# A change to a kernel

A Trainium2 kernel in raw Bass. Each change is traced through the code before it is run; then its result is given, and at the end why.

## The inputs

The reference program's inputs, by name, type and shape:

~~~text
x: float32 [1, 48, 128, 128]
L0_conv_qkv_w: float32 [144, 48]
L0_conv_dw_w: float32 [144, 1, 3, 3]
L0_conv_proj_w: float32 [48, 48]
L0_conv_temperature: float32 [1, 1, 1]
L1_conv_w_in: float32 [288, 48]
L1_conv_w_dw: float32 [288, 1, 3, 3]
L1_conv_fft_mask: float32 [288, 1, 1, 8, 5]
L1_conv_w_out: float32 [48, 144]
L2_conv_A_log: float32 [192, 192]
L2_conv_D_param: float32 [192]
L2_conv_W_B: float32 [192, 192]
L2_conv_b_B: float32 [192]
L2_conv_W_C: float32 [192, 192]
L2_conv_b_C: float32 [192]
L2_conv_W_dt: float32 [192, 192]
L2_conv_b_dt: float32 [192]
L3_conv_w1_off: float32 [48, 48, 3, 3]
L3_conv_b1_off: float32 [48]
L3_conv_w2_off: float32 [4, 48, 1, 1]
L3_conv_b2_off: float32 [4]
L3_conv_w1_mod: float32 [48, 48, 3, 3]
L3_conv_b1_mod: float32 [48]
L3_conv_w2_mod: float32 [48, 48, 1, 1]
L3_conv_b2_mod: float32 [48]
~~~

## The kernel

This version passes the check below. Parts that the changes do not touch are left out, as marked.

~~~python
import numpy as np
from contextlib import ExitStack
import concourse.bass as bass
from concourse import mybir
F32 = mybir.dt.float32
BF16 = mybir.dt.bfloat16
F16 = mybir.dt.float16
I32 = mybir.dt.int32
U32 = mybir.dt.uint32
ALU = mybir.AluOpType
ACT = mybir.ActivationFunctionType
AX = mybir.AxisListType
ds = bass.ds
# ... lines 14 to 21 left out
BLK = 512
P = 128
# ... lines 24 to 26 left out
    def sb(self, name, shape, dt=F32):
        return self.ctx.enter_context(self.nc.sbuf_tensor(f"{self.tag}_{name}", shape, dt))
# ... lines 29 to 121 left out
def wait_past(eng, sem, value):
    if not isinstance(value, int) or value > 0:
        eng.wait_ge(sem, value)
# ... lines 125 to 130 left out
        rows = x_split[0:SPAN, ds((row0 + dy) * W, 4 * W)].rearrange("c (r w) -> c r w", w=W)
        o0, o1 = max(0, -dx), W - max(0, dx)
        for half in range(2):
# ... lines 134 to 145 left out
QUADS = KQUARTER // KT
UNITS = 2 * QUADS
# ... lines 148 to 165 left out
        ln = Names(nc, layer, "a")
# ... lines 167 to 194 left out
        scale = n.sb("scale", [P, 2 * C + 8])
# ... lines 196 to 199 left out
        loaded, proj_loaded, cleared, padded, prepared = (n.sem(s) for s in (
            "loaded", "proj_loaded", "cleared", "padded", "prepared"))
# ... lines 202 to 352 left out
def conv3x3_pair(nc, psum, w_split, x_split, x_pair, rows0, signal):
# ... lines 354 to 356 left out
    for k, (half, dy, dx, source) in enumerate(steps):
        o0, o1 = max(0, -dx), W - max(0, dx)
        for b, row0 in enumerate(rows0):
            ins = nc.tensor.matmul(out[b][:, :, o0:o1], w_split[half][:, 3 * (dy + 1) + dx + 1, :],
# ... lines 361 to 363 left out
def project_qkv(nc, image, norm, out_w, halves, values, x_split, x_pair, qk_split, v_split, ones, most):
    with ExitStack() as ctx:
# ... lines 366 to 369 left out
        unit = n.sb("unit", [SPAN, BLK])
# ... lines 371 to 378 left out
        cleared, x_high, lowered_dve, lowered_act, x_low = (n.sem(s) for s in (
            "cleared", "x_high", "lowered_dve", "lowered_act", "x_low"))
        qk_conv, v_conv, squared, norms, rooted, inverse, unit_ready, hi_ready, lo_ready = (n.sem(s) for s in (
# ... lines 382 to 514 left out
        def _(act):
            def split_high(k):
                nc.scalar.activation(x_split[LO, QUARTERS[k]], image[HI, QUARTERS[k]], ACT.Identity, bias=shift,
                                     scale=rstd).then_inc(x_high, 1)
            def lower(k):
                nc.scalar.activation(image[LO, QUARTERS[k]], image[HI, QUARTERS[k]], ACT.Identity, bias=shift,
                                     scale=rstd).then_inc(lowered_act, 1)
# ... lines 522 to 550 left out
def attend(nc, image, halves, values, out_scale, bound, temp, stats):
    with ExitStack() as ctx:
# ... lines 553 to 565 left out
        sums = n.ps("sums", [P, 2, BLK])
# ... lines 567 to 576 left out
        def load_rows(eng, dst, r, src, signal):
            p0 = r * GROUP
            eng.dma_start(dst[p0:p0 + GROUP, 0:CHUNKS - 1, :],
                          src[0:full].rearrange("(j p) q -> p j q", p=GROUP)).then_inc(signal, 16)
            eng.dma_start(dst[p0:p0 + tail, CHUNKS - 1, :], src[full:full + tail]).then_inc(signal, 16)
# ... lines 582 to 628 left out
        def _(pe):
            def score(n):
                b, g, slot = n // QUADS, n % QUADS, n // QUADS % 2
                if g == 0:
                    pe.wait_ge(q_loaded[slot], 128 * (b // 2 + 1))
# ... lines 634 to 645 left out
            def weigh_high(u):
                b, g, slot = u // UNITS, u % UNITS, u // UNITS % 2
# ... lines 648 to 655 left out
            def weigh_low(u):
                g, slot = u % UNITS, u // UNITS % 2
# ... lines 658 to 671 left out
        def _(act):
# ... lines 673 to 679 left out
            for u in range(ALL_UNITS):
                act.wait_ge(scores_ready, u + 1)
                wait_past(act, used, u + 1 - RING)
                nc.scalar.activation(prob[:, u % RING, :], scores[:, u % SLOTS_S, :], ACT.Exp, bias=bound[:, 0:1],
                                     scale=temp[:, 0:1]).then_inc(prob_ready, 1)
# ... lines 685 to 734 left out
PATCH = 8
HALF = PATCH // 2
# ... lines 737 to 740 left out
SLAB = PATCH + 2
# ... lines 742 to 750 left out
def patch_filter_layer(nc, image, gmean, norm, sems, ident, d, stats, kept_image, kept):
    with ExitStack() as ctx:
# ... lines 753 to 776 left out
        loaded, masks_loaded, dwa_loaded, cleared, made = (n.sem(s) for s in (
            "loaded", "masks_loaded", "dwa_loaded", "cleared", "made"))
        staged, turned, turned_copied, spectrum, spectrum_copied, mixed, masked, inverted, placed, halo = (
            n.sem(s) for s in ("staged", "turned", "turned_copied", "spectrum", "spectrum_copied", "mixed", "masked",
# ... lines 781 to 785 left out
        def load_masks(sp):
            for dst, src in ((mask[0:64, :], d["mask"]), (mask[64:P, :], d["mask"]), (mask2[0:64, :], d["mask_mirror"]),
                             (mask2[64:P, :], d["mask_mirror"])):
                sp.dma_start(dst, src).then_inc(masks_loaded, 16)
# ... lines 790 to 804 left out
        def make_diagonals(act):
            act.wait_ge(dwa_loaded, 16)
            for t in range(TAPS):
                nc.scalar.activation(diag[:, t, :], ident[:, :], ACT.Copy, scale=dwa[:, t:t + 1]).then_inc(made, 1)
# ... lines 809 to 836 left out
        def _(pe):
            def depthwise(k, ph, taps):
                for t in taps:
# ... lines 840 to 843 left out
                    for out, row0, nrow in ((ps_d, 0, HALF), (ps_m, HALF, PE_ROWS - HALF)):
                        src = slab_a[:, ph, t // 3 + row0:t // 3 + row0 + nrow, t % 3:t % 3 + W]
# ... lines 846 to 858 left out
            def transform(r, hf, ph, conv, out):
# ... lines 860 to 878 left out
                for t in range(4):
                    wait_past(pe, masked, q * 4 + max(0, t - 1))
                    nc.tensor.matmul(ps_y[:, t % 2, 0:MIX], spec[:, t, :], w_in[:, :], start=True,
                                     stop=True).then_inc(mixed, 1)
                for b, c0 in ((0, 0), (1, P)):
                    use = hf * 3 + b
                    wait_past(pe, placed, q * 3 + b - 1)
                    for t in range(4):
                        if b == 0:
                            pe.wait_ge(masked, q * 4 + t + 1)
# ... lines 889 to 921 left out
        def _(act):
            def stage(r, hf):
                q = r * 2 + hf
                wait_past(act, turned, q)
                src = image[HI, ds(r * (PATCH * W) + W, PATCH * W)].rearrange(
                    "c (y p x) -> c p y x", y=PATCH, x=PATCH)[:, 8 * hf:8 * hf + 8]
                dst = staged_x.rearrange("c (p y x) -> c p y x", y=PATCH, x=PATCH)
                nc.scalar.activation(dst, src, ACT.Identity, bias=norm[HI, 1:2], scale=norm[HI, 0:1]).then_inc(staged, 1)
# ... lines 930 to 940 left out
            def place(r, hf, ph, b):
# ... lines 942 to 945 left out
                if b < 2:
                    slab = (slab_a, slab_b)[b]
                    dst = slab[:, ph, 2:SLAB, columns].rearrange("c y (p x) -> c y p x", x=PATCH)
                    src = ps_i[:, use % 2, :].rearrange("c (p y x) -> c y p x", y=PATCH, x=PATCH)
                else:
                    dst = slab_c[:, ph, 2:HALF + 2, columns].rearrange("c y (p x) -> c y p x", x=PATCH)
                    src = ps_i[0:SPAN, use % 2, 0:BLK // 2].rearrange("c (p y x) -> c y p x", y=HALF, x=PATCH)
                nc.scalar.copy(dst, src).then_inc(placed, 1)
# ... lines 954 to 1023 left out
        def _(dve):
            def tap(sem, acc, slab, w, k, t, ph, row0, nrow):
                if t > 0:
                    dve.wait_ge(sem, k * TAPS + t)
                src = slab[:, ph, row0 + t // 3:row0 + t // 3 + nrow, t % 3:t % 3 + W]
                out = acc[:, ph, 0:nrow, :]
                if t == 0:
                    ins = nc.vector.tensor_scalar(out, src, w[:, t:t + 1], None, ALU.mult)
                else:
                    ins = nc.vector.scalar_tensor_tensor(out=out, in0=src, scalar=w[:, t:t + 1], in1=out,
                                                         op0=ALU.mult, op1=ALU.add)
                ins.then_inc(sem, 1)
# ... lines 1036 to 1067 left out
            def count(j):
                dve.wait_ge(added, j + 2)
                nc.vector.bn_stats(stats[HI, ds(j, 1), :].rearrange("c a b -> c (a b)"),
                                   image[HI, ds(j * BLK + W, BLK)]).then_inc(counted, 1)
            def mix(r, hf):
                q = r * 2 + hf
                for t in range(4):
# ... lines 1075 to 1077 left out
                    nc.vector.tensor_tensor(ym[:, t, :], ps_y[:, t % 2, 0:MIX], mask[:, :], ALU.mult).then_inc(masked, 1)
# ... lines 1079 to 1129 left out
D = C * WIN * WIN
D1 = D - P
NT = H // WIN
L = NT * NT
HALF_D = D // 2
GD = 6
NG = D // GD
CH = 1024
# ... lines 1138 to 1145 stand in the diff
SIGMOID_1 = float(1.0 / (1.0 + np.exp(-1.0)))
def scan_layer(nc, image, gmean, norm, sems, ident, d, stats, kept_image, kept):
    parts = nc.dram_tensor("parts", [D, 2, 3, L], BF16, kind="Internal").ap()
    y_rows = nc.dram_tensor("y_rows", [D, L], F32, kind="Internal").ap()
# ... lines 1150 to 1156 stand in the diff
    return y_rows, skip_rows, kept_image, returned
def project_tokens(nc, image, gmean, norm, sems, d, b_c, parts, skip_rows, kept, stats):
    with ExitStack() as ctx:
        n = Names(nc, ctx, "t")
        w_bc = n.sb("w_bc", [SPAN, WIN, 4, P])
        w_dt = n.sb("w_dt", [SPAN, WIN, D])
        w_u = n.sb("w_u", [SPAN, WIN, D])
        bias_bc = n.sb("bias_bc", [P, 4])
# ... lines 1165 to 1169 left out
        first = n.sb("first", [HALF_D, 2, BLK])
# ... lines 1171 to 1173 left out
        both = n.sb("both", [HALF_D, 2, BLK])
        rest = n.sb("rest", [HALF_D, 2, 2, BLK])
        part = n.sb("part", [HALF_D, 2, 3, 2, BLK], BF16)
        names = ("loaded", "cleared", "paired_dve", "paired_act", "dt_ready", "u_ready", "bc_ready", "bc_copied",
                 "absolute", "exponential", "logarithm", "softened", "positive", "softplus", "delta_u", "skipped",
                 "split", "low_split", "skip_stored", "part_stored0", "part_stored1")
        (loaded, cleared, paired_dve, paired_act, dt_ready, u_ready, bc_ready, bc_copied,
         absolute, exponential, logarithm, softened, positive, softplus, delta_u, skipped,
         split, low_split, skip_stored, part_stored0, part_stored1) = (n.sem(s) for s in names)
        part_stored = [part_stored0, part_stored1]
        nblk = L // BLK
        nload = 9
        def load_weights(sp):
            for dst, src in ((bias_bc[:, :], d["b_bc"]), (bias_dt[:, :], d["b_dt"]), (skip_w[:, :], d["skip"])):
                sp.dma_start(dst, src).then_inc(loaded, 16)
            sp.wait_ge(cleared, 3)
            for dst, src in ((w_bc, d["w_bc"]), (w_dt, d["w_dt"]), (w_u, d["w_pick"])):
                for rows, places in ((LO, slice(0, WIN)), (HI, slice(WIN, 2 * WIN))):
                    sp.dma_start(dst[rows], src[:, places]).then_inc(loaded, 16)
            sp.wait_ge(kept, 16 * 2 * NPR)
            sp.wait_ge(loaded, 16 * nload)
# ... lines 1195 to 1203 stand in the diff
            pool.wait_ge(cleared, 7)
        group_norm(nc, "gn2", image, gmean, norm, sems, False, beside_sync=load_weights, beside_pool=clear,
                   stats_ready=stats)
        ps_b = n.ps("ps_b", [P, 4, BLK])
        ps_dt = n.ps("ps_dt", [HALF_D, 2, BLK])
        ps_u = n.ps("ps_u", [HALF_D, 2, BLK])
        block = ctx.enter_context(nc.Block())
# ... lines 1211 to 1214 left out
        def _(sp):
            def tokens(i):
                for half in range(2):
                    rows = slice(half * HALF_D, (half + 1) * HALF_D)
                    sp.wait_ge(skipped, i * 2 + half + 1)
                    sp.nop(nofuse=True)
                    sp.dma_start(skip_rows[rows, ds(i * BLK, BLK)], skip[:, :]).then_inc(skip_stored, 16)
                    for k in range(3):
                        if k < 2:
                            sp.wait_ge(split, i * 6 + half * 3 + (1, 3)[k])
# ... lines 1225 to 1227 left out
                        sp.dma_start(parts[rows, :, k, ds(i * BLK, BLK)], part[:, half, k, :, :]).then_inc(
# ... lines 1229 to 1235 left out
        def _(pool):
            def low_parts(i):
                for half in range(2):
                    nlow = i * 4 + half * 2
                    pool.wait_ge(split, i * 6 + half * 3 + 3)
# ... lines 1241 to 1248 left out
        def _(pe):
            def project(out, w, i):
                for b in range(WIN):
                    rows = image[0:SPAN, ds(i * (16 * W) + W, 16 * W)].rearrange(
# ... lines 1253 to 1256 left out
            def deltas(i, first=False):
                for half in range(2):
# ... lines 1259 to 1261 left out
                    f = slice(half * HALF_D, (half + 1) * HALF_D)
                    project(ps_dt[:, half, :], lambda b: w_dt[:, b, f], i).then_inc(dt_ready, 1)
            def inputs(i, first=False):
                for half in range(2):
                    if not first:
                        pe.wait_ge(skipped, (i - 1) * 2 + half + 1)
                    pe.nop(nofuse=True)
                    f = slice(half * HALF_D, (half + 1) * HALF_D)
                    project(ps_u[:, half, :], lambda b: w_u[:, b, f], i).then_inc(u_ready, 1)
# ... lines 1271 to 1277 stand in the diff
            pe.wait_ge(paired_act, 1)
            deltas(0, True)
            stats(0, True)
            pe.wait_ge(paired_dve, 5)
            pe.wait_ge(paired_act, 3)
            deltas(1)
            inputs(0, True)
# ... lines 1285 to 1291 left out
        def _(act):
            def first_absolute(i):
                act.wait_ge(dt_ready, i * 2 + 2)
                wait_past(act, softened, i * 2)
                for half in range(2):
                    nc.scalar.activation(first[:, half, :], ps_dt[:, half, :], ACT.Abs,
                                         bias=bias_dt[:, half:half + 1]).then_inc(absolute, 1)
            def second_absolute(j):
                act.wait_ge(softened, j * 2 + 2)
                wait_past(act, softplus, j * 2)
                for half in range(2):
                    nc.scalar.activation(second[:, half, :], once[:, half, :], ACT.Abs,
                                         bias=bias_two[:, half:half + 1]).then_inc(absolute, 1)
            def exponentials(i, levels):
                for level, t in levels:
                    act.wait_ge(absolute, i * 4 + level * 2 + 2)
                    nc.scalar.activation(t[:, :, :], t[:, :, :], ACT.Exp, scale=-1.0).then_inc(exponential, 1)
            def logarithms(i, levels):
                for level, t in levels:
                    act.wait_ge(exponential, i * 2 + level + 1)
                    nc.scalar.activation(t[:, :, :], t[:, :, :], ACT.Ln, bias=1.0).then_inc(logarithm, 1)
            def copy_stats(i, ks):
# ... lines 1314 to 1326 stand in the diff
                first_absolute(i)
                exponentials(i, levels)
                copy_stats(i, (0, 1))
                logarithms(i, levels)
                copy_stats(i, (2, 3))
            act.sem_inc(absolute, 2)
            act.sem_inc(exponential, 1)
            act.sem_inc(logarithm, 1)
            for k in (0, 2, 3):
                nc.scalar.activation(rows_of(HI, k, 1), rows_of(HI, k, 1), ACT.Identity, bias=norm[HI, 1:2],
                                     scale=norm[HI, 0:1]).then_inc(paired_act, 1)
# ... lines 1338 to 1349 left out
        def _(dve):
# ... lines 1351 to 1363 left out
            def finish(j):
                for half in range(2):
# ... lines 1366 to 1369 left out
                    wait_past(dve, split, nsplit)
# ... lines 1371 to 1376 left out
                    nc.vector.tensor_scalar(skip[:, :], ps_u[:, half, :], skip_w[:, half:half + 1], SIGMOID_1,
# ... lines 1378 to 1380 left out
                    nc.vector.tensor_copy(part[:, half, 0, :, :], both[:, :, :]).then_inc(split, 1)
                    dve.wait_ge(split, nsplit + 1)
                    wait_past(dve, low_split, j * 4 + half * 2 - 2)
                    nc.vector.tensor_tensor(rest[:, half, :, :], both[:, :, :], part[:, half, 0, :, :],
                                            ALU.subtract).then_inc(split, 1)
                    dve.wait_ge(split, nsplit + 2)
                    nc.vector.tensor_copy(part[:, half, 1, :, :], rest[:, half, :, :]).then_inc(split, 1)
# ... lines 1388 to 1391 left out
            for k, part_k, a in ((1, LO, 0), (1, HI, 1), (2, LO, 0), (3, LO, 0)):
                pair(part_k, k, a)
# ... lines 1394 to 1399 left out
                soften(i)
                finish(i - 1)
                rectify(i)
            finish(nblk - 1)
def scan(nc, image, d, b_c, parts, y_rows, kept_image, returned):
    with ExitStack() as ctx:
        n = Names(nc, ctx, "h")
# ... lines 1407 to 1421 stand in the diff
        y = n.ps("y", [P, BLK])
        picked = n.ps("picked", [P, BLK])
# ... lines 1424 to 1432 stand in the diff
            def _(sp):
                for dst, src in ((decay[:, :], d["a_log"]), (spread_f, d["spread"]), (diagonal[:, :], d["diagonal"]),
                                 (pick[:, :], d["pick"])):
                    sp.dma_start(dst, src).then_inc(loaded, 16)
                sp.wait_ge(loaded, 64)
            @block.scalar
# ... lines 1439 to 1442 left out
            def _(dve):
# ... lines 1444 to 1446 left out
                nc.vector.memset(picked[:, :], 0.0).then_inc(negated, 1)
# ... lines 1448 to 1454 left out
        halves = [slice(h * BLK, (h + 1) * BLK) for h in range(CH // BLK)]
        @block.sync
        def _(sp):
            def load(g, c):
                wait_past(sp, delta_ready, g * STEPS + SLOTS * (c - 1))
                wait_past(sp, du_ready, g * STEPS + SLOTS * (c - 1))
                sp.nop(nofuse=True)
                src = parts[ds(g * GD, GD), :, :, c * CH:(c + 1) * CH].rearrange("f a p l -> (f a p) l")
                sp.dma_start(rows[0:ROWS_G, c % 2, :], src).then_inc(rows_loaded[c % 2], 16)
# ... lines 1464 to 1474 stand in the diff
                        load(g, c)
                    if c >= 2:
                        for half in range(2):
                            store(g, c - 2, half)
                    elif not first:
                        for half in range(2):
                            store(g - 1, NCH + c - 2, half)
            load(0, 0)
            load(0, 1)
            group(0, first=True)
            with sp.Fori(1, NG) as g:
                group(g)
            for c in range(NCH - 2, NCH):
# ... lines 1488 to 1494 stand in the diff
                s, c, slot = g * STEPS + k, k // SLOTS % NCH, k % SLOTS
                if slot == 0:
                    pe.wait_ge(rows_loaded[c % 2], (g * (NCH // 2) + k // SLOTS // 2 + 1) * 16)
                wait_past(pe, state_ready, s - 1)
                for cols in halves:
                    last = nc.tensor.matmul(keep[:, k % 2, cols], spread[:, 0, slot, :], rows[:, c % 2, cols],
                                            start=True, stop=True)
                last.then_inc(delta_ready, 1)
            def delta_u(g, k):
                s, c, slot = g * STEPS + k, k // SLOTS % NCH, k % SLOTS
                if slot == 0:
                    pe.wait_ge(rows_loaded[c % 2], (g * (NCH // 2) + k // SLOTS // 2 + 1) * 16)
                wait_past(pe, du_copied, s)
                for cols in halves:
# ... lines 1509 to 1561 stand in the diff
                s = g * STEPS + k
                act.wait_ge(du_ready, s + 1)
                wait_past(act, drive_ready, s - 2)
                nc.scalar.copy(du_sb[k % 3], du[:, :]).then_inc(du_copied, 1)
            def exponential(g, k):
                s = g * STEPS + k
                act.wait_ge(delta_ready, s + 1)
                nc.scalar.activation(keep[:, k % 2, :], keep[:, k % 2, :], ACT.Exp,
# ... lines 1570 to 1578 stand in the diff
                        copy_du(g, k + 2)
                    if not last or k + 1 < STEPS:
                        exponential(g, k + 1)
                    c, slot = k // SLOTS, k % SLOTS
                    if slot in (5, 8) and not (first and c == 0):
                        gy, cy = (g, c - 1) if c else (g - 1, NCH - 1)
                        copy_y(gy, cy, (slot - 5) // 3)
# ... lines 1586 to 1588 left out
            for g in range(NG):
                group(g, first=g == 0, last=g == NG - 1)
            act.wait_ge(state_ready, NG * STEPS)
            act.wait_ge(unit_ready, (NG * NCH - 1) * UNITS_Y)
            for k in range(2):
                px = slice(k * NPIX // 4, (k + 1) * NPIX // 4)
                act.dma_start(image[HI, W + px.start:W + px.stop], kept_image[:, px]).then_inc(returned[k], 16)
            for half in range(2):
                copy_y(NG - 1, NCH - 1, half)
        @block.vector
        def _(dve):
            def recur(g, k):
                s, c, slot = g * STEPS + k, k // SLOTS, k % SLOTS
                if slot == 0:
                    wait_past(dve, unit_ready, (g * NCH + c - 1) * UNITS_Y)
                dve.wait_ge(drive_ready, s + 1)
                dve.wait_ge(keep_ready, s + 1)
                initial = 0.0 if c == 0 else state[1 - c % 2][:, slot, CH - 1:CH]
                nc.vector.tensor_tensor_scan(out=state[c % 2][:, slot, :], data0=keep[:, k % 2, :],
# ... lines 1608 to 1624 stand in the diff
                    recur(g, k)
            for g in range(NG):
                group(g, first=g == 0)
            for slot in range(SLOTS):
                slot_extract(NG, 0, slot)
        @block.gpsimd
        def _(pool):
            def group(g):
                for k in range(STEPS):
                    s, c, slot = g * STEPS + k, k // SLOTS, k % SLOTS
                    pool.wait_ge(du_copied, s + 1)
                    wait_past(pool, state_ready, s - 2)
                    b = b_c[0 if slot < GD else 1]
                    nc.gpsimd.tensor_tensor(drive[k % 3], du_sb[k % 3], b[:, c * CH:(c + 1) * CH],
                                            ALU.mult).then_inc(drive_ready, 1)
            for g in range(NG):
# ... lines 1641 to 1662 left out
NTILE, PER = L // P, 4
NSUM = NTILE // PER
def box_layer(nc, image, gmean, norm, sems, ident, d, stats, out, y_rows, skip_rows, kept_image, returned):
    cells = nc.dram_tensor("cells", [NPIX, PAIR_ROW], F32, kind="Internal").ap()
    with ExitStack() as ctx:
# ... lines 1668 to 1674 left out
        b1 = n.sb("b1", [SPAN, 1])
# ... lines 1676 to 1682 left out
        columns, running, down = table_part[:, 0], table_part[:, 1], table_part[:, 2:4]
# ... lines 1684 to 1697 left out
        (cleared, loaded, absolute, made, summed, weights_made, rows_scaled, weights_split) = (n.sem(name) for name in (
            "cleared", "loaded", "absolute", "made", "summed", "weights_made", "rows_scaled", "weights_split"))
# ... lines 1700 to 1708 left out
        weighed, reduced, divided, turned, added, stored = (n.sem(name) for name in (
            "weighed", "reduced", "divided", "turned", "added", "stored"))
        pads = (slice(0, W), slice((1 + H) * W, (2 + H) * W))
        with ExitStack() as joining, nc.Block() as block:
# ... lines 1713 to 1726 left out
            def _(sp):
# ... lines 1728 to 1734 left out
                for dst, src in ((w1[:, :, LO], d["w1_off"]), (w1[:, :, HI], d["w1_mod"]), (b1[LO, :], d["b1_off"]),
# ... lines 1736 to 1739 left out
                    sp.dma_start(dst, src).then_inc(loaded, 16)
# ... lines 1741 to 1745 left out
            def _(pool):
# ... lines 1747 to 1752 left out
                def make(ins):
                    ins.then_inc(made, 1)
# ... lines 1755 to 1783 left out
            def _(pe):
                for k in range(NTILE):
# ... lines 1786 to 1790 left out
                    for place in range(4):
                        src = y_in[:, g % 2, k % PER, :].rearrange("p (c q) -> p q c", q=4)[:, place]
# ... lines 1793 to 1801 left out
            def _(dve):
# ... lines 1803 to 1808 left out
                for k in range(NTILE):
# ... lines 1810 to 1812 left out
                    for a in range(WIN):
                        px = image[HI, W + k * 4 * W:W + (k + 1) * 4 * W].rearrange(
                            "c (y a x b) -> c a y x b", a=WIN, b=WIN, x=NT)[:, a]
                        src = turned_y[:, k % 4, 2 * a:2 * a + 2, :].rearrange("c b (y x) -> c y x b", x=NT)
                        nc.vector.tensor_tensor(px, src, px, ALU.add).then_inc(y_added, 1)
# ... lines 1818 to 1830 left out
        def split_weights(pool):
            inv = row_scale[:, SPAN:2 * SPAN]
            nc.gpsimd.tensor_tensor(w1, w1, inv.unsqueeze(1).broadcast_to([C, 9, SPAN]), ALU.mult).then_inc(weights_made, 1)
# ... lines 1834 to 1848 left out
        def _(sp):
# ... lines 1850 to 1854 left out
            for i in range(NGROUP):
                sp.wait_ge(added, i + 1)
                sp.dma_start(out[:, i * BLK:(i + 1) * BLK], image[HI, i * BLK + W:(i + 1) * BLK + W]).then_inc(stored, 16)
            sp.wait_ge(stored, 16 * NGROUP)
# ... lines 1859 to 1943 left out
        def _(act):
            def split_high(k):
                nc.scalar.activation(x_split[LO, quarters[k]], image[HI, quarters[k]], ACT.Identity, bias=norm[HI, 1:2],
                                     scale=norm[HI, 0:1]).then_inc(x_high, 1)
            def lower(k):
                nc.scalar.activation(image[LO, quarters[k]], image[HI, quarters[k]], ACT.Identity, bias=norm[HI, 1:2],
                                     scale=norm[HI, 0:1]).then_inc(lower_act, 1)
            def activate(i):
                act.wait_ge(convolved, i + 1)
                wait_past(act, headed, i - 1)
                nc.scalar.activation(act1[:, i % 2, :], ps_c[:, i % 2, :], ACT.Gelu, bias=b1[:, 0:1],
                                     scale=back[:, 0:1]).then_inc(activated, 1)
# ... lines 1956 to 1969 left out
            for split in w_split:
                nc.scalar.copy(split[HI, :, :], split[LO, :, :]).then_inc(weights_split, 1)
# ... lines 1972 to 1994 left out
        def _(dve):
# ... lines 1996 to 2025 left out
            def row(y):
# ... lines 2027 to 2029 left out
                nc.vector.tensor_tensor(prod[:, :, :], got[:, s, :].rearrange("p (k c) -> p k c", c=C),
                                        weight[:, y, :].unsqueeze(2).broadcast_to([P, 16, C]), ALU.mult).then_inc(weighed, 1)
# ... lines 2032 to 2088 left out
class Boxes:
# ... lines 2090 to 2102 left out
        self.part = n.sb("x_part", [P, r, 2, 2, 2])
        self.area = n.sb("x_area", [P, H])
    def then(self, ins):
        self.count += 1
        ins.then_inc(self.step, 1)
# ... lines 2108 to 2112 left out
        rows = slice(y0, y1)
# ... lines 2114 to 2139 left out
    def weights(self, y0, y1):
        nc, then, r = self.nc, self.then, y1 - y0
        edge, pos, cell, fraction, part, size = (self.edge[:, 0:r], self.pos[:, 0:r], self.cell[:, 0:r], self.above[:, 0:r],
                                                 self.part[:, 0:r], self.size[:, 0:r])
        rows = slice(y0, y1)
# ... lines 2145 to 2152 left out
        for ey in range(2):
            for dy in range(2):
                dst = self.weight[:, rows, 8 * ey:8 * ey + 8].rearrange("p y (e b s) -> p y e b s", b=2, s=2)
# ... lines 2156 to 2161 left out
    def scales(self, p):
        rows = slice(p * PIECE_Y, (p + 1) * PIECE_Y)
# ... lines 2164 to 2166 left out
        self.then(tt(scales, scales, self.area[:, rows].unsqueeze(2).broadcast_to([P, PIECE_Y, C]), ALU.mult))
        self.then(self.nc.vector.reciprocal(scales, scales))
def real_fourier(m=PATCH):
    half = m // 2
# ... lines 2171 to 2173 left out
    y, x = np.meshgrid(np.arange(m), np.arange(m), indexing="ij")
    rows, freqs = [], []
    for ky, kx in pairs:
        a = 2 * np.pi * (ky * y + kx * x) / m
        rows += [np.cos(a).ravel() * np.sqrt(2) / m, np.sin(a).ravel() * np.sqrt(2) / m]
        freqs += [(ky, kx)] * 2
    for ky, kx in alone:
        rows.append(np.cos(2 * np.pi * (ky * y + kx * x) / m).ravel() / m)
        freqs.append((ky, kx))
    return np.array(rows), freqs
def constants():
    basis, _ = real_fourier()
    two = np.zeros((P, P))
    two[0:64, 0:64] = two[64:P, 64:P] = basis
    pixel = (np.arange(W, dtype=np.float32) + np.float32(0.5)) / np.float32(W) * np.float32(2) - np.float32(1)
    group = np.zeros((SPAN, SPAN), np.float32)
    group[64:, 64:] = np.kron(np.eye(C // 3), np.full((3, 3), 1 / 3))
    spread = np.zeros((GD, 2, 3, 2, SLOTS, P), np.float32)
    for f in range(GD):
        low, columns = (f, slice(0, HALF_K)) if f < GD // 2 else (f - GD // 2, slice(HALF_K, P))
        for kind in range(2):
            spread[f, kind, :, kind, f, :] = 1
            spread[f, kind, :, kind, GD + low, columns] = 1
# ... lines 2197 to 2203 stand in the diff
            pick[c, place, c, place] = 1
    pick = pick.reshape(C, 4, D)
    return {
        "gmean": group,
        "ident": np.eye(P, dtype=np.float32),
# ... lines 2209 to 2215 stand in the diff
        "fourier_fwd": np.ascontiguousarray(two.T).astype(np.float32),
    }
def mix_order(a, axis):
    a = np.moveaxis(a, axis, -1)
    out = np.zeros(a.shape[:-1] + (MIX,), a.dtype)
    out[..., 0:P] = a[..., 0:P]
    out[..., P:2 * P] = a[..., HID:HID + P]
# ... lines 2223 to 2225 left out
def host_layout(i):
    f = np.ascontiguousarray
# ... lines 2228 to 2232 left out
    def tiles(w):
        return np.stack([w[..., 0:P], np.concatenate([w[..., P:D]] * 2, -1)], -2)
    a = i["L2_conv_A_log"]
    first = a[:, 0:P].reshape(NG, GD, P)
    last = a[:, P:D].reshape(NG, 2, GD // 2, D1).transpose(0, 2, 1, 3).reshape(NG, GD // 2, P)
    a_log = np.concatenate([first, last], 1).reshape(NG * SLOTS, P).T
# ... lines 2239 to 2288 left out
        rows = scan_layer(nc, image, gmean, norm, sems, ident, d, stats, kept_image, kept)
# ... lines 2290 to 2301 left out
~~~

## The check

Each version is built for the chip and then run in the instruction-level simulator with its race detector on. The run must end, and the outputs must be finite and agree with the reference within bounds. A version can fail by a data race, a semaphore race, a deadlock, NaN or inf, wrong values, a read of memory that it has not written, or a refusal by the build. The simulator fills memory that was never written with NaN and refuses most reads of bytes that still belong to an earlier tile.

## Change 1, to the kernel above

~~~diff
--- before.py
+++ after.py
@@ -1138,8 +1138,12 @@
 NCH = L // CH
 SLOTS = GD + GD // 2
 STEPS = SLOTS * NCH
-TB = 32
+TB = 16
 UNIT = GD * TB
+HALF_UNITS = 4
+PAIRS = BLK // (2 * TB)
+PADDED = PAIRS * 3 * TB
+SECTIONS = BLK // (HALF_UNITS * TB)
 UNITS_Y = CH // P
 ROWS_G = GD * 2 * 3
 HALF_K = P // 2
@@ -1150,7 +1154,7 @@
     skip_rows = nc.dram_tensor("skip_rows", [D, L], F32, kind="Internal").ap()
     with ExitStack() as layer:
         ln = Names(nc, layer, "s")
-        b_c = [ln.sb(name, [P, L]) for name in ("b0", "b1", "c0", "c_even", "c_odd")]
+        b_c = [ln.sb(name, [P, L]) for name in ("b0", "b1")] + [ln.sb(name, [P, L // BLK, PADDED]) for name in ("c0", "c1")]
         project_tokens(nc, image, gmean, norm, sems, d, b_c, parts, skip_rows, kept, stats)
         returned = [ln.sem(f"returned{k}") for k in range(4)]
         scan(nc, image, d, b_c, parts, y_rows, kept_image, returned)
@@ -1195,9 +1199,10 @@
         def clear(pool):
             for t in (w_bc[:, :, :, :], w_dt[:, :, :], w_u[:, :, :]):
                 nc.gpsimd.memset(t, 0.0).then_inc(cleared, 1)
-            for k, t in enumerate((b_c[3][HALF_K:P, :], b_c[4][0:HALF_K, :])):
+            for k, t in enumerate((b_c[2], b_c[3])):
                 pool.wait_ge(cleared, 3 + k)
-                nc.gpsimd.memset(t, 0.0).then_inc(cleared, 1)
+                gaps = t[:, :, :].rearrange("p h (j e t) -> p (h j) e t", e=3, t=TB)[:, :, 1, :]
+                nc.gpsimd.memset(gaps, 0.0).then_inc(cleared, 1)
             pool.wait_ge(loaded, 16 * nload)
             nc.gpsimd.tensor_scalar(bias_neg[:, :], bias_dt[:, :], -1.0, None, ALU.mult).then_inc(cleared, 1)
             nc.gpsimd.tensor_scalar(bias_two[:, :], bias_dt[:, :], 2.0, None, ALU.mult).then_inc(cleared, 1)
@@ -1271,7 +1276,7 @@
             def stats(i, first=False):
                 for k in range(4):
                     if not first:
-                        pe.wait_ge(bc_copied, (i - 1) * 5 + (1, 2, 3, 5)[k])
+                        pe.wait_ge(bc_copied, (i - 1) * 4 + k + 1)
                     pe.nop(nofuse=True)
                     project(ps_b[:, k, :], lambda b: w_bc[:, b, k, :], i).then_inc(bc_ready, 1)
             pe.wait_ge(paired_dve, 1)
@@ -1314,13 +1319,13 @@
                 for k in ks:
                     act.wait_ge(bc_ready, i * 4 + k + 1)
                     act.nop(nofuse=True)
-                    if k < 3:
-                        nc.scalar.activation(b_c[k][:, ds(i * BLK, BLK)], ps_b[:, k, :], ACT.Identity,
-                                             bias=bias_bc[:, k:k + 1]).then_inc(bc_copied, 1)
+                    dst, src = b_c[k], ps_b[:, k, :]
+                    if k < 2:
+                        dst = dst[:, ds(i * BLK, BLK)]
                     else:
-                        for to, part_k in ((3, slice(0, HALF_K)), (4, slice(HALF_K, P))):
-                            nc.scalar.activation(b_c[to][part_k, ds(i * BLK, BLK)], ps_b[part_k, k, :], ACT.Identity,
-                                                 bias=bias_bc[part_k, k:k + 1]).then_inc(bc_copied, 1)
+                        dst = dst[:, ds(i, 1), :].rearrange("p h (j e t) -> p (h j) e t", e=3, t=TB)[:, :, 0:3:2, :]
+                        src = src.rearrange("p (e j t) -> p j e t", e=2, t=TB)
+                    nc.scalar.activation(dst, src, ACT.Identity, bias=bias_bc[:, k:k + 1]).then_inc(bc_copied, 1)
             levels = ((0, second), (1, first))
             def step(i):
                 second_absolute(i - 1)
@@ -1407,15 +1412,15 @@
         decay = n.sb("decay", [P, NG * SLOTS])
         spread = n.sb("spread", [P, 2, SLOTS, P], BF16)
         diagonal = n.sb("diagonal", [P, TB])
-        pick = n.sb("pick", [P, 4])
+        pick = n.sb("pick", [P, SECTIONS])
         rows = n.sb("rows", [P, 2, CH], BF16)
         state_odd = n.sb("state_odd", [P, SLOTS, CH])
-        y_sb = n.sb("y_sb", [P, 2, UNIT])
+        y_sb = n.sb("y_sb", [P, HALF_UNITS * UNIT])
         room = [image[:, W + k * CH:W + (k + 1) * CH] for k in range(NPIX // CH)]
         state_even = image[:, W:W + SLOTS * CH].rearrange("p (s t) -> p s t", t=CH)
         state = [state_even, state_odd[:, :, :]]
         drive, du_sb = room[SLOTS:SLOTS + 3], room[SLOTS + 3:SLOTS + 6]
-        masked = [room[SLOTS + 6][:, k * 2 * UNIT:(k + 1) * 2 * UNIT] for k in range(2)]
+        masked = [room[SLOTS + 6][:, k * HALF_UNITS * UNIT:(k + 1) * HALF_UNITS * UNIT] for k in range(2)]
         spread_f = state_odd[0:ROWS_G, 0:2 * SLOTS * P // CH + 1, :].rearrange("p s t -> p (s t)")[:, 0:2 * SLOTS * P]
         keep = n.ps("keep", [P, 2, CH])
         du = n.ps("du", [P, CH])
@@ -1424,9 +1429,9 @@
         loaded, decayed, negated = n.sem("loaded"), n.sem("decayed"), n.sem("negated")
         y_stored = [n.sem("y_stored0"), n.sem("y_stored1")]
         rows_loaded = [n.sem("rows_loaded0"), n.sem("rows_loaded1")]
-        names = ("delta_ready", "du_ready", "du_copied", "keep_ready", "drive_ready", "state_ready", "unit_ready",
+        names = ("delta_ready", "du_ready", "du_copied", "keep_ready", "drive_ready", "state_ready", "unit_lower", "unit_ready",
                  "extracted", "selected", "y_copied")
-        (delta_ready, du_ready, du_copied, keep_ready, drive_ready, state_ready, unit_ready, extracted, selected,
+        (delta_ready, du_ready, du_copied, keep_ready, drive_ready, state_ready, unit_lower, unit_ready, extracted, selected,
          y_copied) = (n.sem(s) for s in names)
         with nc.Block() as block:
             @block.sync
@@ -1464,11 +1469,10 @@
             def store(g, c, half):
                 sp.wait_ge(y_copied, (g * NCH + c) * 2 + half + 1)
                 sp.nop(nofuse=True)
-                for q in range(4):
-                    t0 = c * CH + half * BLK + q * P
-                    dst = y_rows[ds(g * GD, GD), t0:t0 + P].rearrange("f (b t) -> b f t", t=TB)
-                    sp.dma_start(dst, y_sb[32 * q:32 * q + 4, half, :].rearrange(
-                        "b (f t) -> b f t", t=TB)).then_inc(y_stored[half], 16)
+                t0, run = c * CH + half * BLK, HALF_UNITS * TB
+                dst = y_rows[ds(g * GD, GD), t0:t0 + BLK].rearrange("f (r x) -> r f x", x=run)
+                src = y_sb[32 * half:32 * half + SECTIONS, :].rearrange("r (f x) -> r f x", x=run)
+                sp.dma_start(dst, src).then_inc(y_stored[half], 16)
             def group(g, first=False):
                 for c in range(NCH):
                     if not (first and c < 2):
@@ -1488,7 +1492,7 @@
                 for half in range(2):
                     store(NG - 1, c, half)
             for stored in y_stored:
-                sp.wait_ge(stored, NG * NCH * 64)
+                sp.wait_ge(stored, NG * NCH * 16)
         @block.tensor
         def _(pe):
             def delta(g, k):
@@ -1509,53 +1513,71 @@
                     last = nc.tensor.matmul(du[:, cols], spread[:, 1, slot, :], rows[:, c % 2, cols],
                                             start=True, stop=True)
                 last.then_inc(du_ready, 1)
-            def unit(g, c, q):
-                h = state[c % 2]
-                w = (g * NCH + c) * UNITS_Y + q
+            def products(g, c, q, stat, k, e, last):
+                h, half, u = state[c % 2], q // HALF_UNITS, q % HALF_UNITS
+                half_d = GD // 2
+                if stat == 2:
+                    d0, d1, s0 = 0, GD, 0
+                else:
+                    d0, d1, s0 = (half_d, GD, GD) if last else (0, half_d, GD)
+                for tb in range(4):
+                    t0 = half * BLK + (e * 4 + tb) * HALF_UNITS * TB + u * TB
+                    col = (tb * HALF_UNITS + u) * 3 * TB + e * TB
+                    out = y[tb * 2 * TB:(tb + 1) * 2 * TB, u * UNIT + d0 * TB:u * UNIT + d1 * TB]
+                    ins = nc.tensor.matmul(out.rearrange("p (f t) -> p f t", t=TB), b_c[stat][k, c * 2 + half, col:col + 2 * TB],
+                                           h[k, s0:s0 + d1 - d0, t0:t0 + TB], start=stat == 2 and e == 0, stop=last and e == 1)
+                return ins
+            def unit_low(g, c, q):
                 if q == 0:
                     pe.wait_ge(state_ready, (g * NCH + c + 1) * SLOTS)
-                if q % 2 == 0:
-                    wait_past(pe, extracted, (g * NCH + c) * (UNITS_Y // 2) + q // 2)
-                half_d = GD // 2
-                for stat, d0, d1, s0 in ((2, 0, GD, 0), (3, 0, half_d, GD), (4, half_d, GD, GD)):
-                    for tb in range(4):
-                        t0 = q * P + tb * TB
-                        part = slice(tb * TB, (tb + 1) * TB)
-                        out = y[part, (q % 2) * UNIT + d0 * TB:(q % 2) * UNIT + d1 * TB].rearrange("p (f t) -> p f t", t=TB)
-                        last = nc.tensor.matmul(out, b_c[stat][:, c * CH + t0:c * CH + t0 + TB],
-                                                h[:, s0:s0 + d1 - d0, t0:t0 + TB], start=stat == 2, stop=stat == 4)
-                last.then_inc(unit_ready, 1)
+                if q % HALF_UNITS == 0:
+                    wait_past(pe, extracted, (g * NCH + c) * 2 + q // HALF_UNITS)
+                for e in range(2):
+                    products(g, c, q, 2, slice(0, P), e, False)
+                for e in range(2):
+                    ins = products(g, c, q, 3, slice(0, HALF_K), e, False)
+                ins.then_inc(unit_lower, 1)
+            def unit_high(g, c, q):
+                pe.wait_ge(unit_lower, (g * NCH + c) * UNITS_Y + q + 1)
+                for e in range(2):
+                    ins = products(g, c, q, 3, slice(HALF_K, P), e, True)
+                ins.then_inc(unit_ready, 1)
             def select(g, c, i):
-                e = (g * NCH + c) * (UNITS_Y // 2) + i
+                e = (g * NCH + c) * 2 + i
                 pe.wait_ge(extracted, e + 1)
-                if i % 2 == 0:
-                    wait_past(pe, y_copied, (g * NCH + c) * 2 + i // 2)
-                for j in range(2):
-                    q = (2 * i + j) % 4
-                    last = nc.tensor.matmul(picked[32 * q:32 * q + 4, 0:UNIT], pick[:, :],
-                                            masked[i % 2][:, j * UNIT:(j + 1) * UNIT], start=True, stop=True)
-                last.then_inc(selected, 1)
-            def slot_steps(g, c, k, first=False):
-                if not (first and c == 0):
-                    gy, cy = (g, c - 1) if c else (g - 1, NCH - 1)
-                    if k % 2 == 0 and k >= 2:
-                        select(gy, cy, k // 2 - 1)
-                    if k < UNITS_Y:
-                        unit(gy, cy, k)
+                wait_past(pe, y_copied, e - 1)
+                nc.tensor.matmul(picked[32 * i:32 * i + SECTIONS, 0:HALF_UNITS * UNIT], pick[:, :], masked[i],
+                                 start=True, stop=True).then_inc(selected, 1)
+            def behind(g, c, first=False):
+                if first and c == 0:
+                    return None
+                return (g, c - 1) if c else (g - 1, NCH - 1)
+            def slot_low(g, c, k, first=False):
+                gc = behind(g, c, first)
+                if gc and k < UNITS_Y:
+                    unit_low(*gc, k)
+            def slot_high(g, c, k, first=False):
+                gc = behind(g, c, first)
+                if gc and k < UNITS_Y:
+                    unit_high(*gc, k)
+                if gc and k % HALF_UNITS == 0 and k:
+                    select(*gc, k // HALF_UNITS - 1)
             def group(g, first=False, last=False):
                 for k in range(STEPS):
                     if not last or k + 2 < STEPS:
                         delta_u(g, k + 2)
+                    slot_low(g, k // SLOTS, k % SLOTS, first)
                     if not last or k + 1 < STEPS:
                         delta(g, k + 1)
-                    slot_steps(g, k // SLOTS, k % SLOTS, first)
+                    slot_high(g, k // SLOTS, k % SLOTS, first)
             delta_u(0, 0)
             delta(0, 0)
             delta_u(0, 1)
             for g in range(NG):
                 group(g, first=g == 0, last=g == NG - 1)
             for k in range(SLOTS):
-                slot_steps(NG, 0, k)
+                slot_low(NG, 0, k)
+                slot_high(NG, 0, k)
         @block.scalar
         def _(act):
             def copy_du(g, k):
@@ -1570,9 +1592,12 @@
                                      scale=decay[:, ds(g * SLOTS + k // STEPS * SLOTS + k % SLOTS, 1)]).then_inc(keep_ready, 1)
             def copy_y(g, c, half):
                 m = (g * NCH + c) * 2 + half
-                act.wait_ge(selected, 2 * m + 2)
-                wait_past(act, y_stored[half], (g * NCH + c) * 64)
-                nc.scalar.activation(y_sb[:, half, :], picked[:, 0:UNIT], ACT.Copy, scale=SIGMOID_1).then_inc(y_copied, 1)
+                act.wait_ge(selected, m + 1)
+                wait_past(act, y_stored[half], (g * NCH + c) * 16)
+                rows = slice(32 * half, 32 * half + SECTIONS)
+                nc.scalar.activation(y_sb[rows, :].rearrange("r (f u t) -> r u f t", u=HALF_UNITS, t=TB),
+                                     picked[rows, 0:HALF_UNITS * UNIT].rearrange("r (u f t) -> r u f t", f=GD, t=TB),
+                                     ACT.Copy, scale=SIGMOID_1).then_inc(y_copied, 1)
             def group(g, first=False, last=False):
                 for k in range(STEPS):
                     if not last or k + 2 < STEPS:
@@ -1608,17 +1633,18 @@
                                              data1=drive[k % 3], initial=initial, op0=ALU.mult,
                                              op1=ALU.add).then_inc(state_ready, 1)
             def extract(g, c, i):
-                e = (g * NCH + c) * (UNITS_Y // 2) + i
-                dve.wait_ge(unit_ready, (g * NCH + c) * UNITS_Y + 2 * i + 2)
+                e = (g * NCH + c) * 2 + i
+                dve.wait_ge(unit_ready, (g * NCH + c) * UNITS_Y + (i + 1) * HALF_UNITS)
                 wait_past(dve, selected, e - 1)
                 split = "p (f t) -> p f t"
-                nc.vector.tensor_tensor(masked[i % 2].rearrange(split, t=TB), y[:, 0:2 * UNIT].rearrange(split, t=TB),
-                                        diagonal[:, :].unsqueeze(1).broadcast_to([P, 2 * GD, TB]),
+                nc.vector.tensor_tensor(masked[i].rearrange(split, t=TB),
+                                        y[:, 0:HALF_UNITS * UNIT].rearrange(split, t=TB),
+                                        diagonal[:, :].unsqueeze(1).broadcast_to([P, HALF_UNITS * GD, TB]),
                                         ALU.mult).then_inc(extracted, 1)
             def slot_extract(g, c, slot, first=False):
-                if slot % 2 == 0 and slot >= 2 and not (first and c == 0):
+                if slot % HALF_UNITS == 0 and slot and not (first and c == 0):
                     gy, cy = (g, c - 1) if c else (g - 1, NCH - 1)
-                    extract(gy, cy, slot // 2 - 1)
+                    extract(gy, cy, slot // HALF_UNITS - 1)
             def group(g, first=False):
                 for k in range(STEPS):
                     slot_extract(g, k // SLOTS, k % SLOTS, first)
@@ -2197,7 +2223,8 @@
     spread = spread.reshape(ROWS_G, 2 * SLOTS * P)
     place_in_block = np.arange(P)
     diagonal = (place_in_block[:, None] % TB == np.arange(TB)[None, :]).astype(np.float32)
-    block_of = (place_in_block[:, None] // TB == np.arange(4)[None, :]).astype(np.float32)
+    section = place_in_block // TB % 2 * 4 + place_in_block // (2 * TB)
+    section_of = (section[:, None] == np.arange(SECTIONS)[None, :]).astype(np.float32)
     pick = np.zeros((C, 4, C, 4), np.float32)
     for c in range(C):
         for place in range(4):
@@ -2209,7 +2236,7 @@
         "fourier_inv": (two / 2).astype(np.float32),
         "spread": spread,
         "diagonal": diagonal,
-        "pick": block_of,
+        "pick": section_of,
         "w_pick": pick,
         "triangle": np.ascontiguousarray(np.stack([np.triu(np.ones((P, P), np.float32), -k) for k in range(2)], 1)),
         "centre": np.ascontiguousarray(np.stack(np.broadcast_arrays(pixel[:, None], pixel[None, :]), -1)),
~~~

### Trace

1. The hunks in order.
   - Constants: TB 32→16, so UNIT=96; new HALF_UNITS=4, PAIRS=16, PADDED=768, SECTIONS=8.
   - `b_c`: b0, b1 stay `[P, L]`; c0, c1 become `[P, L // BLK, PADDED]`; c_even and c_odd go.
   - `clear`: memsets the middle 16 of every 48 columns in c0 and c1.
   - PE `stats`: `bc_copied` counted 4 per block.
   - `copy_stats`: one copy per k, into the padded layout for k≥2.
   - `scan` buffers: `pick`, `y_sb`, `masked` reshaped; new semaphore `unit_lower`.
   - SP `store` and its final wait: one DMA per half.
   - PE: `unit` split into low and high, `select` halved in count, the order inside `group` altered.
   - ACT `copy_y`, DVE `extract`: new counts and shapes.
   - Constants: `section_of`, a new pick matrix.

2. Sizes. The indexing gives D=192, C=48, L=4096, NCH=4, SLOTS=9, NG=32. Old `b_c`: 5×4096×4 = 81,920 bytes per partition. New: 2×16,384 + 2×(8×768×4 = 24,576) = 81,920. `y_sb` stays 384 floats; `masked` uses 768 of 1024 columns of room 15. PSUM is unaltered: keep 4 banks, du 2, y 1, picked 1. No growth there.

3. Are all bytes of c0/c1 written before matmuls read them? A column in a 48-wide group belongs to e=0 (0–15), the gap (16–31) or e=2 (32–47). `[:, :, 1, :]` zeroes the gap in all 128 groups, since h's step 768 equals 16×48 and merges. The copy writes `0:3:2`, the two outer thirds, for each block i. All 768×8 columns are covered on 128 partitions. `cleared` still counts 3, 4, 5, then 7, which `pool.wait_ge(cleared, 7)` meets. The memset and the copies touch disjoint columns; `clear` also runs inside `group_norm`, before the later `nc.Block()`.

4. Is the copy legal and rightly placed? Destination and source are both `[P,16,2,16]`, three free dimensions, fp32, ScalarE from PSUM to SBUF. Source token is e·256 + j·16 + t and it lands in group j, outer third e. `products` uses col = (tb·4+u)·48 + e·16, width 32. With e=0 that reads data then zeros; with e=1 zeros then data. State tokens are (e·4+tb)·64+u·16 = e·256+(tb·4+u)·16. These agree: tb=3, u=3, e=1 gives j=15 and token 496, columns 736–767. The last column fits PADDED.

5. `bc_copied`: the four copies per i run in order k=0..3. PE reuses `ps_b[:, k, :]` after (i−1)·4+k+1; for i=1, k=3 that is 4, the fourth copy. The count closes.

6. Does K=64 on c1 replace the zeroed halves? Partitions 0–63 of slots GD..GD+2 hold features 0–2, partitions 64–127 features 3–5, as `low, columns` in `spread` says. The low call takes `slice(0, HALF_K)` with d0=0,d1=3; the high call `slice(HALF_K, P)` with 3,6. `tiles` duplicates the last 64 states on both halves, so both row halves hold the coefficients. Row starts 0 and 64 and output starts 0/32/64/96 are positions the Trainium skill's TensorE page allows.

7. Do accumulation flags lose a partial sum? The skill's PSUM page says a first matmul clears written bits over the bank in the touched quadrants, leaving data. Unit u starts only at stat 2, e=0, once per quadrant tb, over columns u·96..u·96+95. Its e=1 and stat-3 matmuls add there. Before unit u+1 starts, unit u's high products are issued. Intervening delta matmuls write `keep`, another bank. A cleared bit on unit u's finished columns does no harm: nothing adds to them again.

8. Can low and high row tiles collide in y? That page warns that different row tiles may not write one bank together. The low row tile is followed by `pe.wait_ge(unit_lower, ...)` before the high one; `unit_lower` is incremented by the last low matmul, and matmuls complete in program order. For chunk 0, q=0 the wait is 1. After high comes a stat-2 product with K=128: its row groups include 64–127, so in any one quadrant it shares the sub-arrays of the earlier tile. Other quadrants do not collide. The tail loop, with no delta between, has the same pattern.

9. y against DVE. Chunk m, q=0 waits `extracted` 2m; q=4 waits 2m+1. `extract(m,0)` waits `unit_ready` 8m+4, `extract(m,1)` 8m+8. For m=127 these are 1020 and 1024, and the tail issues k=0..7. No PE write overlaps a read of y.

10. Do masked and picked get reused early? extract e waits `selected` e−1; masked[i] was last read by select e−2, the (e−1)th increment. `select` e writes partitions 32i..32i+7 and waits `y_copied` e−1, which includes copy e−2 of those rows. Could copy e−1 be running in the other quadrant? Different quadrants are allowed; also extract e follows a later recur whose `keep_ready` comes from an ACT instruction queued after that copy.

11. Is there a cycle in the new order? At slot 0 PE now does delta_u(2), then the low unit waiting for all nine previous states, then delta(1). The previous state 8 needs delta(8), issued two steps earlier; delta for new slot 0 is out as well. At slot 4 PE waits for extract 0, which DVE meets after recur(3); delta(3) was issued in step 2 and unit 3 in step 3. ACT's slot-5 copy needs select 0 from PE step 4, whose delta(5) needs only recur(3). At slot 8, select 1 needs extract 1 after recur(7), whose exponential ACT issued in step 6. PE's delta(9) needs recur(7) too. The final slot_low/slot_high calls meet matching DVE and ACT tails. No cycle.

12. Values on the way out. Partition p has tb=p//32, e=p//16%2; `diagonal` keeps t=p%16; `section_of` maps it to e·4+tb. `picked` columns are (u f t); `copy_y` turns them to (f u t), eight partitions from 0 or 32 on both sides. `store` reads x=u·16+t and writes `f (r x)`, token r·64+x. Correct for r=7: tokens 448–511.

13. DMA reuse. `copy_y` of chunk n waits n·16 on `y_stored[half]`; one DMA per half per chunk gives exactly that. The final wait is 128·16=2048. Returning image rows 0–7 waits `unit_ready` 1016, after the last even chunk's reads, including the high ones.

14. Lines 1641 to 1662 are left out, so any use of the changed counts there cannot be judged.

15. Forecast: no printed line yields a fault. The riskiest new access is the split row tiles accumulating into y's bank, closed by `pe.wait_ge(unit_lower, ...)`; reuse of the single y buffer is closed by the `extracted` waits. A pass is expected.

Verdict before the run: it passes the check (chance of passing: 83 in 100).

### Result

The version failed with a data race.

~~~text
PsumBankConflict: PSUM bank conflict (core 0): PE WRITE(h_y) and the earlier PE WRITE(h_y) both use PSUM bank 6, partitions 0-31, and nothing orders them: the earlier instruction is PE instruction #35337 and engine PE is only synchronized with PE instructions through #35330. PSUM collision: two Tensor Engine matmuls from different row tiles (stationary operands at SBUF partitions 64 and 0, tiling mode 64x32) write the same PSUM bank quadrant (partitions 0-31 and 0-31) without ordering. The PE array runs different row tiles of one tiling mode concurrently; on trn2 this is NRT error 1004 (PSUM_COLLISION) at 4 or more fp32 columns per matmul and silently wrong sums at 1-2 columns.
Prior Instruction I-57297 :  PE Matmult out=[dt.float32@h_y_set+48:[[512, 32], [1, 48]]] in=[dt.float32@k_image_set+1120640:[[17408, 64], [1024, 3], [1, 16]], dt.float32@s_c1_set+393232:[[6144, 64], [1, 32]]] start_tensor_calc=False stop_tensor_calc=True tile_size=(64, 32) tile_position=(64, 0) 
Current Instruction I-57312 :  PE Matmult out=[dt.float32@h_y_set+96:[[512, 32], [1, 48]]] in=[dt.float32@k_image_set+6288:[[17408, 64], [1024, 3], [1, 16]], dt.float32@s_c1_set+48:[[6144, 64], [1, 32]]] start_tensor_calc=False stop_tensor_calc=False tile_size=(64, 32) tile_position=(0, 0) 
~~~

## Trying a fix

Bank 6 holds `y`. The earlier write, `h_y_set+48`, is unit 0's high product with `e=1`, `tb=0`: K rows from partition 64, columns 48–95. The current write, `h_y_set+96`, is unit 1's low product with `e=0`, `tb=0`: rows from 0. The change's `slice(0, HALF_K)` and `slice(HALF_K, P)` make these two row tiles of mode 64x32. `unit_lower` orders low before high within one unit only. From unit 0 to unit 1 no wait covers the high products, since `extracted` is awaited only at q=0 and q=4. Step 8 trusted the intervening K=128 products, but they signal nothing. A repair needs completion of the previous `unit_high` before the stat-3 low products. `unit_ready` counts exactly that; waiting there serves all units and the tail, and leaves stat 2 unheld.

~~~diff
--- before.py
+++ after.py
@@ -1535,4 +1535,5 @@
                 for e in range(2):
                     products(g, c, q, 2, slice(0, P), e, False)
+                wait_past(pe, unit_ready, (g * NCH + c) * UNITS_Y + q)
                 for e in range(2):
                     ins = products(g, c, q, 3, slice(0, HALF_K), e, False)
~~~

Unit w of the whole run now waits for w increments of `unit_ready`, one from each earlier unit's last high product; for w=0 `wait_past` emits nothing. Those products precede the wait in PE's own queue, so it cannot deadlock, and no buffer grows. Both directions between the row tiles are then ordered. What remains is a fault hidden behind this early stop, in `picked`, the stores or the values; the recounted indices and counts make that unlikely. Chance of passing: 88 in 100.

The patched version passed the check.

The run confirms that the missing order from one unit's high products to the next unit's low products was the fault, and no further fault showed; the patched version was not run on a chip. The wait cures it. At q=0 and q=4 it repeats what `extracted` already guarantees. The try's statement that `extracted` is awaited only there overlooks `select`, which awaits it at slots 4 and 8; those waits order no further handover between the row tiles. The same wait at the top of `unit_low` would also serve, holding stat 2 back too.

## Why change 1 failed

The PSUM page of the Trainium skill gives the deciding rule: different row tiles may not write one bank at the same time, and software must synchronize them. Before the change every product into `y` used all 128 rows, with zeroed halves in c_even and c_odd, so no split row tiles met there. On a chip an overlap would give error 1004; whether the K=128 products already prevent it is unsettled.

The trace in hindsight. Step 8 raised the right rule and closed low to high within one unit. It then dismissed the other direction with "it shares the sub-arrays of the earlier tile", taking shared sub-arrays for order. It compared the high product with the stat-2 product and not with the next `products(g, c, q, 3, slice(0, HALF_K), e, False)`.

The printed code showed the gap: in the failing version the one PE wait on `unit_lower` stands in `unit_high`, and PE has none on `unit_ready`. At q=1 `unit_low` meets no wait at all, because both of its waits are conditional on q. Step 8's remark that the tail has the same pattern should have counted as a second exposure.

Step 15 repeats the error: `pe.wait_ge(unit_lower, ...)` closes one direction. The `extracted` counts of step 9 hold, but they order PE against DVE and reach the row tiles only at q=0 and q=4. Two slips elsewhere had no part in the failure. Step 10's second reason does not hold in the tail, where DVE runs `slot_extract` with no `recur` between, so `select` 255 may run beside copy 254; their different quadrants make that safe. The "image rows 0–7" of step 13 are the first eight stretches of `CH` pixels, `room[0]` to `room[7]`.

To carry over. When different row tiles of one tiling mode write one PSUM bank quadrant, check that a semaphore wait, direct or through another engine, or an explicit drain orders every handover. In a loop over two such tiles these are first tile to second, and second tile to the next iteration's first. Do not count full-K matmuls lying between as that wait.
